# A change to a kernel

A Trainium2 kernel in raw Bass. Each change is traced through the code before it is run; then its result is given, and at the end why.

## The inputs

From the reference program:

~~~python
kernel_name = 'mk_gnn_ffn_d2_gnn_r8_5fb8da'
~~~

The reference program's inputs, by name, type and shape:

~~~text
x: float32 [6250, 256]
src: int32 [100000]
dst: int32 [100000]
L0_gnn_weight: float32 [256, 256]
L0_gnn_attn_l: float32 [4, 64]
L0_gnn_attn_r: float32 [4, 64]
L0_ffn_router_w1: float32 [256, 128]
L0_ffn_router_b1: float32 [128]
L0_ffn_router_w2: float32 [128, 6]
L0_ffn_router_b2: float32 [6]
L0_ffn_expert_w1: float32 [6, 256, 256]
L0_ffn_expert_b1: float32 [6, 256]
L0_ffn_expert_w2: float32 [6, 256, 256]
L0_ffn_expert_b2: float32 [6, 256]
L0_ffn_expert_w3: float32 [6, 256, 256]
L0_ffn_expert_b3: float32 [6, 256]
L1_gnn_W: float32 [256, 256]
L1_gnn_att_src: float32 [4, 64]
L1_gnn_att_dst: float32 [4, 64]
L1_gnn_bias: float32 [256]
L1_ffn_Wg: float32 [256, 8]
L1_ffn_bg: float32 [8]
L1_ffn_W1: float32 [8, 256, 1024]
L1_ffn_b1: float32 [8, 1024]
L1_ffn_W2: float32 [8, 1024, 256]
L1_ffn_b2: float32 [8, 256]
~~~

## The kernel

This version passes the check below. Parts that the changes do not touch are left out, as marked.

~~~python
import concourse.bass as bass
from concourse import mybir
from contextlib import ExitStack
F32 = mybir.dt.float32
I32 = mybir.dt.int32
F32R = mybir.dt.float32r
BF16 = mybir.dt.bfloat16
ALU = mybir.AluOpType
ACT = mybir.ActivationFunctionType
AX = mybir.AxisListType
P = 128
NODES, DIM = 6250, 256
EDGES = 100000
HEADS, CH = 4, 64
TILES = -(-NODES // P)
TAIL = NODES - (TILES - 1) * P
BODY = 7
TRIPS = TILES // BODY
# ... lines 19 to 21 left out
MT = 256
SUB = MT // P
E0, H0, R0 = 6, 256, 128
E1, H1 = 8, 1024
TO, WHICH, SHARE = DIM, DIM + 1, DIM + 3
WIDE = DIM + 5
NODEROWS = TILES * P
MAXT = -(-NODES // MT)
CAP = (MAXT + 1) * MT
NT = (2 * NODES) // MT + E1 + 2
BLANK = max(E0, E1) * CAP
DUMP = BLANK + MT
CHUNKS = (6, 6, 5)
OFFS = (0, 6 * P, 12 * P)
SE = sum(CHUNKS) * P
GRAN = 32
# ... lines 38 to 49 left out
def freed(eng, sem, n):
    eng.wait_ge(sem, n + 1)
class Chain:
    def __init__(self, eng, sem, base=0):
        self.eng, self.sem, self.base, self.n = eng, sem, base, 0
    def mark(self, ins):
        self.n += 1
        ins.then_inc(self.sem, 1)
    def settle(self):
        self.eng.wait_ge(self.sem, self.base + self.n)
    def link(self, ins):
        self.mark(ins)
        self.settle()
def gnn_moe(nc, out, x, src, dst, L0_gnn_weight, L0_gnn_attn_l, L0_gnn_attn_r, L0_ffn_router_w1, L0_ffn_router_b1, L0_ffn_router_w2, L0_ffn_router_b2, L0_ffn_expert_w1, L0_ffn_expert_b1, L0_ffn_expert_w2, L0_ffn_expert_b2, L0_ffn_expert_w3, L0_ffn_expert_b3, L1_gnn_W, L1_gnn_att_src, L1_gnn_att_dst, L1_gnn_bias, L1_ffn_Wg, L1_ffn_bg, L1_ffn_W1, L1_ffn_b1, L1_ffn_W2, L1_ffn_b2):
    with ExitStack() as whole:
        K = Shared()
        K.nc = nc
        def tools(stack, tag):
            def sb(name, shape, dt=F32):
                return stack.enter_context(nc.sbuf_tensor(f"{tag}_{name}", shape, dt))
# ... lines 70 to 75 left out
            def sem(name, software=False):
                if software:
                    return whole.enter_context(nc.semaphore(f"{tag}_{name}"))
                if len(used) == len(bank):
                    bank.append(whole.enter_context(nc.semaphore(f"phase{(K.phase - 1) % 2}_{len(bank)}")))
                used.append(bank[len(used)])
                return used[-1]
# ... lines 83 to 86 left out
        K.banks, K.phase, K.used = ([], []), 0, []
        K.clear_last = clear_last
        K.tools = tools
        sb, pb, sem = tools(whole, "g")
        def dram(name, shape, dt=F32):
            return nc.dram_tensor(name, shape, dt, kind="Internal").ap()
        K.T0 = dram("xt_ar", [TILES * P, DIM + 4])
        K.AL = dram("al", [TILES * P, 4])
# ... lines 95 to 101 stand in the diff
        K.RT = dram("tile_range", [TILES, 2])
        K.X = sb("x", [P, TILES, DIM])
        K.ident = sb("ident", [P, P])
        K.iota = sb("iota", [P, 512])
        K.pid = sb("pid", [P, 1])
        K.valid = sb("valid", [P, 1])
        K.valids = sb("valids", [P, TILES, 1])
        K.dump = sb("dump", [P, TILES, 2])
        K.vneg = sb("vneg", [P, 1])
        K.eps = sb("eps", [P, 1])
        K.tri = sb("tri", [P, P], BF16)
        K.ones = sb("ones", [P, P], BF16)
# ... lines 114 to 119 stand in the diff
        K.AD = sb("as_ad", [P, TILES, 8])
        K.dstI = sb("dst_first", [P, TILES], I32)
        K.srcI = sb("src_first", [P, TILES], I32)
        K.rawA = sb("raw_first", [P, KC * H1])
        K.rawL = sb("raw_last", [P, (H1 // P) * DIM])
        K.BA = sb("bias_hidden", [P, E1 * (H1 // P)])
        K.BL = sb("bias_last", [P, E1, DIM])
        K.weights = {"e0": Weights(K, "e0", sem, E0, H0, (L0_ffn_expert_w1, L0_ffn_expert_b1), (L0_ffn_expert_w3, L0_ffn_expert_b3),
                                   (L0_ffn_expert_w2, L0_ffn_expert_b2)),
                     "e1": Weights(K, "e1", sem, E1, H1, (L1_ffn_W1, L1_ffn_b1), (L1_ffn_W2, L1_ffn_b2))}
        setup(K, src, dst)
# ... lines 131 to 137 stand in the diff
        finish(K, out)
def setup(K, src, dst):
    nc = K.nc
# ... lines 141 to 146 stand in the diff
        padf = sb("padf", [P, SE // P])
# ... lines 148 to 151 left out
        ready = sem("ready")
        stored = sem("stored")
        with nc.Block() as block:
            @block.gpsimd
            def _(gp):
# ... lines 157 to 162 left out
                nc.gpsimd.affine_select(out=K.ident[:, :], in_=K.ident[:, :], compare_op=ALU.not_equal, fill=1.0,
                                        base=0, pattern=[[-1, P]], channel_multiplier=1).then_inc(made, 1)
                nc.gpsimd.affine_select(out=K.tri[:, :], in_=K.ones[:, :], compare_op=ALU.is_gt, fill=0.0,
                                        base=0, pattern=[[1, P]], channel_multiplier=-1).then_inc(made, 1)
            @block.vector
# ... lines 168 to 173 stand in the diff
                ch.mark(nc.vector.memset(K.srcI[:, TILES - 1:TILES], 0))
# ... lines 175 to 187 left out
                ch.link(nc.vector.tensor_copy(dflt[:, :], dload[:, :]))
# ... lines 189 to 200 stand in the diff
                    sp.dma_start(t[0:TAIL, TILES - 1:TILES], s[full:NODES].rearrange("(p o) -> p o", o=1)).then_inc(loaded, 16)
                sp.wait_ge(loaded, 16 * 4)
                K.clear_last(sp)
            @block.scalar
# ... lines 205 to 219 stand in the diff
        self.lo = sb("lo", [TILES, NGRAN])
# ... lines 221 to 223 left out
        self.last = sb("last", [TILES, 1])
# ... lines 225 to 235 left out
        K = self.K
# ... lines 237 to 241 left out
        K = self.K
# ... lines 243 to 248 left out
        nc, K = self.K.nc, self.K
        lo, hi, idx, first, last, span, cnt, cmp = self.lo, self.hi, self.idx, self.first, self.last, self.span, self.cnt, self.cmp
        ch = Chain(v, self.step)
# ... lines 252 to 269 left out
        nc, K = self.K.nc, self.K
        row, inc = self.row, self.inc
        ch = Chain(v, self.step, 13)
# ... lines 273 to 277 left out
def project(K, tag, pre, x=None, gat_weights=None, router=None, gate=None):
    nc = K.nc
    with ExitStack() as stack:
        sb, pb, sem = K.tools(stack, tag)
        routed = not gat_weights
        if pre == "load":
            edges = EdgeRanges(K, sb, sem)
            x_in = sem("x_in", software=True)
# ... lines 286 to 294 left out
        if gat_weights:
            att = sb("att", [P, 2, DIM])
            prod = sb("prod", [P, 2, DIM])
        else:
            bias = sb("bias", [P, NC])
            E = NC
            Y = sb("Y", [P, TILES, WIDE])
            token = sb("token", [P, TILES])
            pad = sb("pad", [P, 2, SUB, WIDE])
            lg = sb("lg", [P, BODY, E])
            p = sb("p", [P, BODY, E])
            c = [sb(f"c{k}", [P, BODY, E]) for k in range(2)]
            M = [sb(f"M{k}", [P, BODY, E]) for k in range(2)]
# ... lines 308 to 311 left out
            before = sb("before", [P, E], BF16)
# ... lines 313 to 319 stand in the diff
        if router:
# ... lines 321 to 327 stand in the diff
            left = sb("left", [P, BODY, 4])
            z = sb("z", [P, BODY, 4])
# ... lines 330 to 337 stand in the diff
        w_ready = sem("w_ready")
        gathered = [sem(f"gathered{j}", software=True) for j in range(BODY)] if pre == "attn0" else None
        rows_in = [sem(f"rows_in{b}") for b in range(2)]
        rows_used = sem("rows_used")
# ... lines 342 to 349 left out
        y_kept = sem("y_kept")
# ... lines 351 to 355 left out
        o_ready = sem("o_ready")
        stored = sem("stored")
        passed = sem("passed")
        og_free = sem("og_free")
        token_made = sem("token_made")
        consts = sem("consts")
        exp_in = sem("exp_in")
        exp_out = sem("exp_out")
# ... lines 364 to 369 stand in the diff
        count_in = sem("count_in")
        pad_made = sem("pad_made")
        ends_ready = sem("ends_ready")
        padded = sem("padded")
        lifts = (rows_used, o_ready, pT_ready, y_kept, pO_ready, yT_ready, rh_ready, og_free)
        if routed:
# ... lines 376 to 379 left out
            end = sb("end", [P, E])
# ... lines 381 to 387 left out
            final = sb("final", [P, 1])
# ... lines 389 to 395 stand in the diff
            ch.link(V.tensor_copy(cnt[:, :], pr[:, 0:E]))
            V.tensor_tensor(K.PADS[:, 0:E], cnt[:, :], region[:, :], ALU.add).then_inc(ends_ready, 1)
            ch.link(V.tensor_tensor(cmp[:, :, :], cnt[:, :].rearrange("p (e o) -> p e o", o=1).to_broadcast([P, E, MAXT]),
# ... lines 399 to 415 left out
            ch.mark(V.tensor_scalar(te[:, :, 1], te[:, :, 1], float(E * CAP), None, ALU.min))
            ch.mark(V.memset(te[:, 0:1, 2:3], 1.0))
# ... lines 418 to 431 stand in the diff
            @block.sync
            def _(sp):
                if gat_weights:
                    wd, first, second = gat_weights
# ... lines 436 to 439 left out
                elif router:
# ... lines 441 to 444 left out
                    sp.dma_start(bias[:, :], b2.partition_broadcast(P)).then_inc(w_in, 16)
                else:
                    wg, bg = gate
                    sp.dma_start(w[:, :, :], wg.rearrange("(k p) n -> p k n", p=P)).then_inc(w_in, 16)
                    sp.dma_start(bias[:, :], bg.partition_broadcast(P)).then_inc(w_in, 16)
                if gate:
                    K.weights["e1"].load_biases(sp)
# ... lines 452 to 470 stand in the diff
                    for e, r0 in enumerate([*ends, E * CAP]):
                        at = slice(r0, r0 + MT) if e == E else bass.ds(r0, MT)
                        sp.dma_start(K.XS[at, :].rearrange("(s p) d -> p s d", p=P), pad[:, e % 2, :, :]).then_inc(padded, 16)
                    sp.wait_ge(padded, 16 * (E + 1))
                def store(i):
                    r0, half = i * (BODY * P), (i % 2) * BODY
                    if not isinstance(i, int):
                        r0, half = sp.snap(r0), sp.snap(half)
                        rows, part = bass.ds(r0, BODY * P), bass.ds(half, BODY)
                    else:
                        rows, part = slice(r0, r0 + BODY * P), slice(half, half + BODY)
                    n_st = (i + 1) * (32 if pre == "load" else 16)
                    if not isinstance(i, int):
                        n_st = sp.snap(n_st)
# ... lines 485 to 490 left out
                    sp.wait_ge(stored, n_st)
                    sp.sem_inc(passed, 1)
                def free(i):
                    sp.wait_ge(o_ready, i * BODY + (BODY + 2) if isinstance(i, int) else sp.snap(i * BODY + (BODY + 2)))
                    sp.sem_inc(og_free, 1)
                if pre == "load":
                    with sp.Fori(0, TRIPS) as i:
# ... lines 498 to 504 stand in the diff
                        if i + 2 < TRIPS:
# ... lines 506 to 511 left out
            def _(gp):
                lift(gp, lifts)
# ... lines 514 to 520 stand in the diff
                        t = i * BODY + j
                        freed(gp, rows_used, max(0, t - BODY + 1))
                        gp.indirect_dma_start(rows[:, j, :], None, K.T0,
                                              bass.IndirectOffsetOnAxis(ap=K.dstI[:, t:t + 1], axis=0)).then_inc(gathered[j], 16)
                        gp.indirect_dma_start(left[:, j, :], None, K.AL,
                                              bass.IndirectOffsetOnAxis(ap=K.srcI[:, t:t + 1], axis=0)).then_inc(gathered[j], 16)
# ... lines 527 to 532 stand in the diff
                if pre == "load":
                    def load(i, to, rows):
                        gp.dma_start(to, rows.rearrange("(t p) d -> p t d", p=P)).then_inc(x_in, 16)
                        gp.wait_ge(x_in, i * 16 + 16)
# ... lines 537 to 542 left out
                    gp.dma_start(K.X[0:TAIL, TILES - 1, :], x[full:NODES, :]).then_inc(x_in, 16)
                    edges.turn(gp)
                    K.weights["e0"].load_first(gp)
# ... lines 546 to 557 stand in the diff
            @block.vector
            def _(v):
                if gat_weights:
                    ch = Chain(v, w_ready)
                    v.wait_ge(w_in, 16 * n_w)
                    for k in range(KC):
                        ch.link(nc.vector.tensor_tensor(prod[:, :, :], att[:, :, :],
                                                        w[:, k:k + 1, 0:DIM].to_broadcast([P, 2, DIM]), ALU.mult))
                        ch.link(nc.vector.tensor_reduce(w[:, k, DIM:DIM + 8],
                                                        prod[:, :, :].rearrange("p n (h c) -> p (n h) c", h=HEADS),
                                                        AX.X, ALU.add))
                if routed:
                    for part in (slice(0, TO), slice(TO + 1, WIDE)):
                        for e in range(2):
                            last = nc.vector.memset(pad[:, e, :, part], 0.0)
# ... lines 573 to 587 stand in the diff
                        v.sem_inc(passed, 1)
                    if pre == "attn0":
# ... lines 590 to 611 left out
                        for j in range(BODY):
                            Xt = K.X[:, tiles(t0 + j, 1), :].rearrange("p o (h c) -> p (o h) c", h=HEADS)
                            nc.vector.tensor_tensor(Xt, Xt, tmp[:, j:j + 1, :].to_broadcast([P, HEADS, CH]),
# ... lines 615 to 626 stand in the diff
                    ch.settle()
                    v.sem_inc(passed, 1)
# ... lines 629 to 632 left out
                def norm(i):
                    t0 = i * BODY
                    v.wait_ge(std_ready, i + 1)
                    nc.vector.reciprocal(rstd[:, :, :], std[:, :, :]).then_inc(rstd_ready, 1)
                    v.wait_ge(rstd_ready, i + 1)
                    freed(v, pT_ready, i * BODY)
                    if routed:
                        freed(v, y_kept, i * BODY)
# ... lines 641 to 647 stand in the diff
                    ch = Chain(v, place_chain, i * placing)
                    freed(v, pO_ready, i + 1)
                    V.tensor_tensor(lg[:, :, :], pO[0][:, 0:BODY * E].rearrange("p (t e) -> p t e", e=E),
                                    bias[:, :].rearrange("p (o e) -> p o e", o=1).to_broadcast([P, BODY, E]), ALU.add).then_inc(o_ready, 1)
# ... lines 652 to 656 left out
                    if router:
                        ch.link(V.tensor_reduce(r[:, :, :], lg[:, :, :], AX.X, ALU.max))
                        V.tensor_tensor(p[:, :, :], lg[:, :, :], r[:, :, :].to_broadcast(te), ALU.subtract).then_inc(exp_in, 1)
                        v.wait_ge(exp_out, i + 1)
                        ch.link(V.tensor_reduce(r[:, :, :], p[:, :, :], AX.X, ALU.add))
                        ch.link(V.reciprocal(r[:, :, :], r[:, :, :]))
# ... lines 663 to 678 stand in the diff
                    V.tensor_tensor(Mb[:, :, :], M[0][:, :, :], M[1][:, :, :], ALU.add).then_inc(masks, 1)
# ... lines 680 to 686 left out
                    for k in range(2):
# ... lines 688 to 701 stand in the diff
                    if routed:
# ... lines 703 to 707 left out
                update(1)
# ... lines 709 to 715 stand in the diff
                    with v.Fori(1, TRIPS - 3) as i:
# ... lines 717 to 719 left out
                trip(TRIPS - 1)
                if pre == "load":
# ... lines 722 to 727 stand in the diff
                    if pre == "attn0":
                        act.wait_ge(z_ready, i + 1)
                        nc.scalar.activation(z[:, :, :], z[:, :, :], ACT.Exp).then_inc(exps_done, 1)
                    act.wait_ge(stats_ready, i + 1)
                    nc.scalar.activation(std[:, :, :], mv[:, :, 1:2], ACT.Sqrt, bias=K.eps[:, 0:1]).then_inc(std_ready, 1)
# ... lines 733 to 736 left out
                with act.Fori(0, TRIPS) as i:
                    t0 = i * BODY
# ... lines 739 to 754 left out
                    for j in range(BODY):
# ... lines 756 to 758 left out
                        if not gat_weights:
                            nc.scalar.activation(Y[:, bass.ds(t0 + j, 1), 0:DIM].rearrange("p o d -> p (o d)"), yg[:, j, :],
                                                 ACT.Copy).then_inc(y_kept, 1)
                        if router:
                            if j:
# ... lines 764 to 770 stand in the diff
                            with act.If(i < TRIPS - 1):
                                deviations(i + 1)
                    if router:
                        hidden(BODY - 1)
                        act.wait_ge(exp_in, i + 1)
# ... lines 776 to 783 stand in the diff
                    pe.wait_ge(y_ready, i * BODY + j + 1)
# ... lines 785 to 842 left out
class Weights:
    def __init__(self, K, tag, sem, E, H, first, last, middle=None):
        HC = H // P
        self.nc = K.nc
        rows = {"a": DIM, "l": H, "m": H}
# ... lines 848 to 853 left out
        self.bias = {"a": K.BA[:, 0:E * HC], "l": K.BL[:, 0:E, :]}
# ... lines 855 to 863 left out
        w, rows = self.of[k]
# ... lines 865 to 880 left out
def experts(K, tag, E, H, func, deep):
    nc = K.nc
    HC = H // P
# ... lines 884 to 886 left out
    W = K.weights[tag]
    with ExitStack() as stack:
        sb, pb, sem = K.tools(stack, tag)
        def parts(name, shape):
            return [sb(f"{name}_{part}", shape, F32R) for part in ("high", "low")]
        WA = parts("WA", [P, KC, H])
        WM = parts("WM", [P, HC, H]) if deep else None
        WL = parts("WL", [P, HC, DIM])
        rawA, rawM, rawL = W.raw["a"], W.raw.get("m"), W.raw["l"]
        xs = [sb(f"xs{b}", [P, SUB, WIDE]) for b in range(2)]
        to_all = sb("to_all", [P, NT, SUB], I32)
        picked = sb("picked", [P, SUB, 2])
        share = sb("share", [P, NT, SUB])
        scaled = sb("scaled", [P, SUB, DIM])
        to = [sb(f"to{b}", [P, SUB], I32) for b in range(2)]
# ... lines 902 to 905 left out
        ob = [sb(f"ob{b}", [P, SUB, DIM]) for b in range(2)]
        pX = [pb(f"pX{b}", [P, KC, MT]) for b in range(2)]
        pH = [pb(f"pH{n}", [P, 512]) for n in range(4)]
        pO = [pb(f"pO{n}", [P, 512]) for n in range(2)]
# ... lines 910 to 913 left out
        x_in = [sem(f"x_in{b}") for b in range(2)]
        to_ready = sem("to_ready")
# ... lines 916 to 919 left out
        scaled_ready = sem("scaled_ready")
        f_ready, fh_ready, fl_ready = sem("f_ready"), sem("fh_ready"), sem("fl_ready")
        m_ready, mh_ready, ml_ready = sem("m_ready"), sem("mh_ready"), sem("ml_ready")
# ... lines 923 to 929 stand in the diff
# ... lines 930 to 932 left out
        def field(eng, t, c, top):
            at = slice(t, t + 1) if isinstance(t, int) else bass.ds(t, 1)
            return eng.value_load(K.TE[0:1, at, c:c + 1].rearrange("o a b -> o (a b)"), min_val=0, max_val=top)
        def expert(eng, t):
            return field(eng, t, 0, E - 1)
# ... lines 938 to 947 left out
        with nc.Block() as block:
            @block.gpsimd
            def _(gp):
                lift(gp, (wl_split, ob_free, ob_free))
                def landed(n):
                    for s in range(SUB):
                        gp.wait_ge(sent[s], n * 16)
                    gp.sem_inc(passed, 1)
                def scatter(t, b):
                    for s in range(SUB):
                        freed(gp, o_ready, t * SUB + (s + 1))
# ... lines 959 to 966 stand in the diff
                    with gp.If(e < E - 1):
                        W.load(gp, "a", e + 1)
                def next_middle(e):
                    freed(gp, wm_split, e + 1)
                    gp.sem_inc(passed, 1)
# ... lines 972 to 1022 left out
            def _(sp):
                def rows(i, b):
                    t = i * 2 + b
                    r0 = field(sp, t, 1, BLANK)
                    if not isinstance(i, int) or i > 0:
                        freed(sp, to_ready, t - 1)
                    sp.dma_start(xs[b][:, :, :], K.XS[bass.ds(r0, MT), :].rearrange("(s p) d -> p s d", p=P)).then_inc(x_in[b], 16)
                rows(0, 0)
                rows(0, 1)
                last = last_pair(sp)
                with sp.Fori(1, sp.snap(last + 1)) as i:
                    rows(i, 0)
# ... lines 1035 to 1039 left out
            def _(pe):
# ... lines 1041 to 1073 left out
                def final(t, b):
# ... lines 1075 to 1081 stand in the diff
                        for s in range(SUB):
                            last = product(pO[s][:, 0:DIM], [a[:, k, s * P:(s + 1) * P] for a in act_in],
                                           [w[:, k, :] for w in WL], k == 0, k == HC - 1)
                    last.then_inc(tile_done, 1)
# ... lines 1086 to 1108 left out
            def _(act):
# ... lines 1110 to 1141 left out
                def trip(i, b, begin, between, end):
# ... lines 1143 to 1154 left out
                    if between:
                        t = r + 1
                        used = (tile_done, 0) if isinstance(t, int) else (tile_done, t - 1)
                        units(t, (b + 1) % 2, mT, W.bias["m"], 2, m_ready, mh_ready, ml_ready, used)
# ... lines 1159 to 1165 stand in the diff
                lift(act, (scaled_ready,))
                act.wait_ge(W.biases, 16 * W.n_biases)
# ... lines 1168 to 1181 left out
            def _(v):
# ... lines 1183 to 1186 left out
                def lows(w, t):
                    e = 0 if isinstance(t, int) and t == 0 else expert(v, t)
                    raw, (high, low), high_done, split = (rawA, WA, wa_high, wa_split) if w == "a" else (rawM, WM, wm_high, wm_split)
                    for p in range(NP):
                        v.wait_ge(high_done, e * NP + (p + 1))
                        V.tensor_tensor(columns(low, p), columns(raw, p), columns(high, p), ALU.subtract).then_inc(split, 1)
                def units(t, b, to, base, h_done, l_done):
                    for u in range(HC):
# ... lines 1195 to 1203 stand in the diff
                    v.wait_ge(picked_ready, t + 1)
                    V.tensor_reduce(share[:, at, :].rearrange("p o s -> p (o s)").rearrange("p (s o) -> p s o", o=1),
                                    picked[:, :, :], AX.X, ALU.add).then_inc(share_ready, 1)
                    V.tensor_copy(to_all[:, at, :].rearrange("p o s -> p (o s)"), xs[b][:, :, TO]).then_inc(to_ready, 1)
                def o_out(t, b):
                    e = expert(v, t)
# ... lines 1210 to 1216 stand in the diff
                                               ALU.mult, ALU.add).then_inc(o_ready, 1)
                def trip(i, b, begin, between, end):
# ... lines 1219 to 1253 left out
def attention(K, bias_in):
    nc = K.nc
    J = range(len(CHUNKS))
    with ExitStack() as stack:
        sb, pb, sem = K.tools(stack, "at")
# ... lines 1259 to 1294 left out
        G = [sb(f"G{j}", [P, CHUNKS[j], DIM + 4]) for j in J]
# ... lines 1296 to 1301 left out
        bias = sb("bias", [P, DIM])
# ... lines 1303 to 1328 left out
        passed = sem("passed")
# ... lines 1330 to 1518 left out
        sb, pb, sem = K.tools(stack, "f")
        moved = [sem(f"moved{n}") for n in range(2)]
        part = (TILES - 1) // 2 * P
        def move(eng, a, rows, signal):
            eng.dma_start(out[a:a + rows * P, :].rearrange("(p r) d -> p r d", p=P),
                          K.XD[a:a + rows * P, :].rearrange("(p r) d -> p r d", p=P)).then_inc(signal, 16)
# ... lines 1525 to 1554 left out
~~~

## The check

Each version is built for the chip and then run in the instruction-level simulator with its race detector on. The run must end, and the outputs must be finite and agree with the reference within bounds. A version can fail by a data race, a semaphore race, a deadlock, NaN or inf, wrong values, a read of memory that it has not written, or a refusal by the build. The simulator fills memory that was never written with NaN and refuses most reads of bytes that still belong to an earlier tile.

## Change 1, to the kernel above

~~~diff
--- before.py
+++ after.py
@@ -95,7 +95,7 @@
         K.T1 = dram("h_as", [TILES * P, DIM + 4])
         K.XS = dram("slot_rows", [DUMP + 2 * P, WIDE])
         K.XD = dram("residual", [NODEROWS + 2 * MT, DIM])
-        K.XE = dram("second_sum", [NODEROWS + 2 * MT, DIM])
+        K.YS = dram("expert_out", [2 * NODEROWS + 2 * MT, DIM])
         K.SRCP = dram("src_padded", [EDGES + SE], I32)
         K.DSTP = dram("dst_padded", [EDGES + SE])
         K.GR = dram("granule_range", [2, NGRAN])
@@ -114,6 +114,7 @@
         K.onesf = sb("onesf", [P, max(TILES, NT)])
         K.POS = sb("slot_of", [P, TILES, 2], I32)
         K.TE = sb("slot_tiles", [P, NT, 3], I32)
+        K.WT = sb("weight_of", [P, TILES, 2])
         K.PADS = sb("pads", [P, E1], I32)
         K.LAST = sb("last_pair", [P, 1], I32)
         K.ET = sb("edge_steps", [1, TILES, 3], I32)
@@ -131,7 +132,7 @@
         project(K, "a0", "load", x=x, gat_weights=(L0_gnn_weight, L0_gnn_attn_r, L0_gnn_attn_l))
         project(K, "a1", "attn0", router=(L0_ffn_router_w1, L0_ffn_router_b1, L0_ffn_router_w2, L0_ffn_router_b2))
         experts(K, "e0", E0, H0, ACT.Relu, True)
-        project(K, "b0", "reload", gat_weights=(L1_gnn_W, L1_gnn_att_src, L1_gnn_att_dst))
+        project(K, "b0", "combine", gat_weights=(L1_gnn_W, L1_gnn_att_src, L1_gnn_att_dst))
         attention(K, L1_gnn_bias)
         project(K, "b1", None, gate=(L1_ffn_Wg, L1_ffn_bg))
         experts(K, "e1", E1, H1, ACT.Gelu, False)
@@ -141,6 +142,7 @@
     with ExitStack() as stack:
         sb, pb, sem = K.tools(stack, "s")
         vdump = sb("vdump", [P, 2])
+        zero = sb("zero", [P, DIM])
         dload = sb("dload", [EROWS, ECOLS], I32)
         dflt = sb("dflt", [EROWS, ECOLS])
         rng = sb("rng", [EROWS, 2, GPR])
@@ -168,6 +170,7 @@
             def _(v):
                 ch = Chain(v, ready)
                 ch.mark(nc.vector.memset(K.X[:, TILES - 1, :], 0.0))
+                ch.mark(nc.vector.memset(zero[:, :], 0.0))
                 ch.mark(nc.vector.memset(padf[:, :], -1.0))
                 ch.mark(nc.vector.memset(padi[:, :], 0))
                 ch.mark(nc.vector.memset(K.dstI[:, TILES - 1:TILES], 0))
@@ -189,12 +192,12 @@
                 gv = dflt[:, :].rearrange("p (g e) -> p g e", e=GRAN)
                 ch.mark(nc.vector.tensor_reduce(rng[:, 0, :], gv, AX.X, ALU.min))
                 ch.mark(nc.vector.tensor_reduce(rng[:, 1, :], gv, AX.X, ALU.max))
-                assert ch.n == 19
+                assert ch.n == 20
             @block.sync
             def _(sp):
                 sp.dma_start(dload[:, :], dst.rearrange("(p e) -> p e", p=EROWS)).then_inc(dst_in, 16)
                 full = (TILES - 1) * P
-                sp.wait_ge(ready, 5)
+                sp.wait_ge(ready, 6)
                 for t, s in ((K.dstI, dst), (K.srcI, src)):
                     sp.dma_start(t[:, 0:TILES - 1], s[0:full].rearrange("(t p) -> p t", p=P),
                                  allow_slow_non_contiguous=True).then_inc(loaded, 16)
@@ -205,15 +208,18 @@
             def _(act):
                 act.dma_start(K.SRCP[0:EDGES].rearrange("(p e) -> p e", p=EROWS),
                               src.rearrange("(p e) -> p e", p=EROWS)).then_inc(stored, 16)
-                act.wait_ge(ready, 5)
+                act.wait_ge(ready, 6)
                 act.dma_start(K.SRCP[EDGES:EDGES + SE].rearrange("(p e) -> p e", p=P), padi[:, :]).then_inc(stored, 16)
                 act.dma_start(K.DSTP[EDGES:EDGES + SE].rearrange("(p e) -> p e", p=P), padf[:, :]).then_inc(stored, 16)
-                act.wait_ge(ready, 17)
+                for k in range(2):
+                    a = k * NODEROWS + NODES
+                    act.dma_start(K.YS[a:(k + 1) * NODEROWS, :], zero[0:NODEROWS - NODES, :]).then_inc(stored, 16)
+                act.wait_ge(ready, 18)
                 act.dma_start(K.DSTP[0:EDGES].rearrange("(p e) -> p e", p=EROWS), dflt[:, :]).then_inc(stored, 16)
-                act.wait_ge(ready, 19)
+                act.wait_ge(ready, 20)
                 for k in range(2):
                     act.dma_start(K.GR[k, :].rearrange("(p g) -> p g", p=EROWS), rng[:, k, :]).then_inc(stored, 16)
-                act.wait_ge(stored, 16 * 6)
+                act.wait_ge(stored, 16 * 8)
 class EdgeRanges:
     def __init__(self, K, sb, sem):
         self.K = K
@@ -313,7 +319,7 @@
             here = sb("here", [P, E])
             rank = sb("rank", [P, BODY, E])
             pos = sb("pos", [P, BODY, 2])
-            top = sb("top", [P, BODY, 2])
+            top = sb("top", [P, BODY, 2]) if gate else None
             gap = sb("gap", [P, BODY, 1])
             share = sb("share", [P, BODY, 1])
             pr = pb("pr", [P, 512])
@@ -321,7 +327,6 @@
             w2 = sb("w2", [P, NC])
             rb1 = sb("rb1", [P, 1])
             rhT = sb("rhT", [P, BODY, P])
-            zeros = sb("zeros", [P, DIM])
             pR = [pb(f"pR{n}", [P, 512]) for n in range(2)]
         if pre == "attn0":
             rows = sb("rows", [P, BODY, DIM + 4])
@@ -330,8 +335,8 @@
             z1 = sb("z1", [P, BODY, 1])
             mix = sb("mix", [P, BODY, DIM])
             tmp = sb("tmp", [P, BODY, CH])
-        if pre == "reload":
-            second = sb("second", [P, 2 * BODY, DIM])
+        if pre == "combine":
+            rows = sb("rows", [P, 2, 2, BODY, DIM])
         pT = [pb(f"pT{n}", [P, 512]) for n in range(2)]
         pO = [pb(f"pO{n}", [P, 512]) for n in range(2)]
         w_in = sem("w_in")
@@ -364,6 +369,7 @@
         masks = sem("masks")
         ranks = sem("ranks")
         slots_ready = sem("slots_ready")
+        moved = sem("moved")
         gap_in = sem("gap_in")
         gap_out = sem("gap_out")
         sent = [sem(f"sent{k}", software=True) for k in range(2)] if routed else None
@@ -389,7 +395,10 @@
         def tables(ch):
             V = nc.vector
             v = ch.eng
+            WT = K.WT
             v.sem_inc(count_in, 1)
+            if router:
+                V.tensor_tensor(WT[:, :, 1:2], WT[:, :, 1:2], WT[:, :, 0:1], ALU.subtract).then_inc(exp_in, 1)
             ch.mark(V.tensor_scalar(kt[:, :], K.iota[:, 0:MAXT], float(MT), None, ALU.mult))
             ch.mark(V.tensor_scalar(tj[:, :], K.iota[:, 0:NT], float(MT), None, ALU.mult))
             v.wait_ge(ranks, TRIPS + 1)
@@ -418,14 +427,19 @@
             ch.mark(V.tensor_tensor(te[:, 1:NT, 2], te[:, 1:NT, 0], te[:, 0:NT - 1, 0], ALU.not_equal))
             ch.settle()
             ch.mark(V.tensor_copy(K.TE[:, :, :], te[:, :, :]))
+            if router:
+                v.wait_ge(exp_out, TRIPS + 1)
+                ch.link(V.tensor_scalar(WT[:, :, 0:1], WT[:, :, 1:2], 1.0, None, ALU.add))
+                ch.link(V.reciprocal(WT[:, :, 0:1], WT[:, :, 0:1]))
+                ch.mark(V.tensor_tensor(WT[:, :, 1:2], WT[:, :, 1:2], WT[:, :, 0:1], ALU.mult))
         n_w = 4 if gat_weights else (4 if router else 2)
         def load_results(sp, i):
             b = i % 2
             if i >= 2:
                 freed(sp, rows_used, i - 1)
-            at = slice(i * BODY * P, (i + 1) * BODY * P)
-            for to, sums in ((K.X[:, i * BODY:(i + 1) * BODY, :], K.XD), (second[:, b * BODY:(b + 1) * BODY, :], K.XE)):
-                sp.dma_start(to, sums[at, :].rearrange("(t p) d -> p t d", p=P)).then_inc(rows_in[b], 16)
+            for k in range(2):
+                a = i * (BODY * P) + k * NODEROWS
+                sp.dma_start(rows[:, b, k, :, :], K.YS[a:a + BODY * P, :].rearrange("(t p) d -> p t d", p=P)).then_inc(rows_in[b], 16)
         def tiles(t, n):
             return slice(t, t + n) if isinstance(t, int) else bass.ds(t, n)
         with nc.Block() as block:
@@ -452,19 +466,15 @@
                 if pre == "load":
                     K.weights["e0"].load_biases(sp)
                 if routed:
-                    sp.wait_ge(consts, 5 if router else 4)
-                    n_st = 32 if router else 16
-                    with sp.Fori(0, TRIPS) as i:
-                        r0 = sp.snap(i * (BODY * P))
-                        freed(sp, y_kept, i * BODY + BODY)
-                        sp.sem_inc(passed, 1)
-                        sp.dma_start(K.XD[bass.ds(r0, BODY * P), :].rearrange("(t p) c -> p t c", p=P),
-                                     K.X[:, bass.ds(i * BODY, BODY), :]).then_inc(stored, 16)
-                        if router:
-                            sp.dma_start(K.XE[bass.ds(r0, BODY * P), :].rearrange("(t p) c -> p t c", p=P),
-                                         zeros[:, :].rearrange("p (o d) -> p o d", o=1).to_broadcast([P, BODY, DIM])).then_inc(stored, 16)
-                        sp.wait_ge(stored, sp.snap(i * n_st + n_st))
-                        sp.sem_inc(passed, 1)
+                    if gate:
+                        with sp.Fori(0, TRIPS) as i:
+                            r0 = sp.snap(i * (BODY * P))
+                            freed(sp, y_kept, i * BODY + BODY)
+                            sp.sem_inc(passed, 1)
+                            sp.dma_start(K.XD[bass.ds(r0, BODY * P), :].rearrange("(t p) c -> p t c", p=P),
+                                         K.X[:, bass.ds(i * BODY, BODY), :]).then_inc(stored, 16)
+                            sp.wait_ge(stored, sp.snap(i * 16 + 16))
+                            sp.sem_inc(passed, 1)
                     sp.wait_ge(pad_made, 2)
                     sp.wait_ge(ends_ready, 1)
                     ends = [sp.value_load(K.PADS[0:1, e:e + 1], min_val=0, max_val=BLANK - MT) for e in range(E)]
@@ -498,7 +508,7 @@
                         store(i)
                         with sp.If(i < TRIPS - 1):
                             free(i)
-                if pre == "reload":
+                if pre == "combine":
                     load_results(sp, 0)
                     load_results(sp, 1)
                     for i in range(TRIPS):
@@ -514,7 +524,7 @@
                 if routed:
                     nc.gpsimd.iota(token[:, :], pattern=[[P, TILES]], base=0, channel_multiplier=1,
                                    allow_small_or_imprecise_dtypes=True).then_inc(token_made, 1)
-                    nc.gpsimd.iota(pad[:, :, :, TO].rearrange("p e s -> p (e s)"), pattern=[[P, 2 * SUB]], base=NODEROWS,
+                    nc.gpsimd.iota(pad[:, :, :, TO].rearrange("p e s -> p (e s)"), pattern=[[P, 2 * SUB]], base=2 * NODEROWS if router else NODEROWS,
                                    channel_multiplier=1, allow_small_or_imprecise_dtypes=True).then_inc(pad_made, 1)
                 def gather(i):
                     for j in range(BODY):
@@ -527,6 +537,8 @@
                 def scatter(i, k):
                     gp.wait_ge(slots_ready, i + 1)
                     freed(gp, y_kept, (i + 1) * BODY)
+                    if router and k == 1:
+                        gp.wait_ge(moved, i + 1)
                     for t in range(i * BODY, (i + 1) * BODY):
                         gp.indirect_dma_start(K.XS, bass.IndirectOffsetOnAxis(ap=K.POS[:, t, k:k + 1], axis=0),
                                               Y[:, t, :], None).then_inc(sent[k], 16)
@@ -546,12 +558,14 @@
                 if gate:
                     K.weights["e1"].load_first(gp)
                 late = 2 if pre == "attn0" else 0
-                for i in range(TRIPS + late):
+                for i in range(TRIPS + late + (1 if router else 0)):
                     if pre == "attn0" and i < TRIPS:
                         gather(i)
-                    if routed and i >= late:
+                    if routed and 0 <= i - late < TRIPS:
                         scatter(i - late, 0)
-                        scatter(i - late, 1)
+                    n = i - late - (1 if router else 0)
+                    if routed and 0 <= n < TRIPS:
+                        scatter(n, 1)
                 if routed:
                     for k in range(2):
                         gp.wait_ge(sent[k], 16 * TILES)
@@ -573,15 +587,13 @@
                     last.then_inc(pad_made, 1)
                     v.wait_ge(token_made, 1)
                     nc.vector.tensor_copy(Y[:, :, TO], token[:, :]).then_inc(consts, 1)
-                    if router:
-                        nc.vector.memset(zeros[:, :], 0.0).then_inc(consts, 1)
                     nc.vector.tensor_scalar(rev[:, :], K.iota[:, 0:E], -1.0, float(E), ALU.mult, ALU.add).then_inc(consts, 1)
                     nc.vector.tensor_scalar(region[:, :], K.iota[:, 0:E], float(CAP), None, ALU.mult).then_inc(consts, 1)
                     nc.vector.memset(before[:, :], 0.0).then_inc(consts, 1)
-                    v.wait_ge(consts, 5 if router else 4)
+                    v.wait_ge(consts, 4)
                 def update(i):
                     t0 = i * BODY
-                    per = {None: 0, "load": 0, "attn0": 6 + 2 * BODY, "reload": 0}[pre] + BODY
+                    per = {None: 0, "load": 0, "attn0": 6 + 2 * BODY, "combine": BODY}[pre] + BODY
                     ch = Chain(v, chain, i * per)
                     if pre == "load":
                         v.wait_ge(x_in, i * 16 + (32 if isinstance(i, int) and i == TRIPS - 1 else 16))
@@ -615,12 +627,16 @@
                                                     ALU.add).then_inc(rows_used, 1)
                         freed(v, rows_used, i * BODY + BODY)
                         v.sem_inc(passed, 1)
-                    if pre == "reload":
-                        v.wait_ge(rows_in[i % 2], i // 2 * 32 + 32)
-                        b = i % 2 * BODY
-                        Xt = K.X[:, t0:t0 + BODY, :]
+                    if pre == "combine":
                         V = nc.vector
-                        V.tensor_tensor(Xt, Xt, second[:, b:b + BODY, :], ALU.add).then_inc(rows_used, 1)
+                        b = i % 2
+                        v.wait_ge(rows_in[b], i // 2 * 32 + 32)
+                        for j in range(BODY):
+                            ch.mark(V.scalar_tensor_tensor(K.X[:, t0 + j, :], rows[:, b, 0, j, :], K.WT[:, t0 + j, 0:1], K.X[:, t0 + j, :], ALU.mult, ALU.add))
+                        ch.settle()
+                        for j in range(BODY):
+                            last = V.scalar_tensor_tensor(K.X[:, t0 + j, :], rows[:, b, 1, j, :], K.WT[:, t0 + j, 1:2], K.X[:, t0 + j, :], ALU.mult, ALU.add)
+                        last.then_inc(rows_used, 1)
                         freed(v, rows_used, i + 1)
                     for j in range(BODY):
                         ch.mark(nc.vector.bn_stats(stats[:, j, :], K.X[:, tiles(t0 + j, 1), :].rearrange("p o d -> p (o d)")))
@@ -641,7 +657,7 @@
                     for j in range(BODY):
                         nc.vector.tensor_scalar(yg[:, j, :], K.X[:, tiles(t0 + j, 1), :].rearrange("p o d -> p (o d)"),
                                                 mv[:, j, 0:1], rstd[:, j, :], ALU.subtract, ALU.mult).then_inc(y_ready, 1)
-                placing = 27 + (4 if router else 0)
+                placing = 25 if router else 27
                 def place(i):
                     V = nc.vector
                     t0 = i * BODY
@@ -663,16 +679,18 @@
                         ch.link(V.tensor_tensor(p[:, :, :], p[:, :, :], r[:, :, :].to_broadcast(te), ALU.mult))
                         val = p
                     for k in range(2):
-                        best = top[:, :, k:k + 1]
+                        best = top[:, :, k:k + 1] if gate else K.WT[:, tiles(t0, BODY), k:k + 1]
                         ch.link(V.tensor_reduce(best, val[:, :, :], AX.X, ALU.max))
                         ch.link(V.tensor_tensor(c[0][:, :, :], val[:, :, :], best.to_broadcast(te), ALU.is_equal))
                         ch.link(V.tensor_tensor(c[0][:, :, :], c[0][:, :, :], of_expert(rev), ALU.mult))
                         ch.link(V.tensor_reduce(r[:, :, :], c[0][:, :, :], AX.X, ALU.max))
-                        ch.mark(V.tensor_scalar(Y[:, tiles(t0, BODY), WHICH + k:WHICH + k + 1], r[:, :, :], -1.0, float(E), ALU.mult, ALU.add))
+                        if gate:
+                            ch.mark(V.tensor_scalar(Y[:, tiles(t0, BODY), WHICH + k:WHICH + k + 1], r[:, :, :], -1.0, float(E), ALU.mult, ALU.add))
                         ch.link(V.tensor_tensor(M[k][:, :, :], c[0][:, :, :], r[:, :, :].to_broadcast(te), ALU.is_equal))
                         if k == 0:
                             ch.link(V.scalar_tensor_tensor(val[:, :, :], M[0][:, :, :], -HUGE, val[:, :, :], ALU.mult, ALU.add))
-                    V.tensor_tensor(gap[:, :, :], top[:, :, 1:2], top[:, :, 0:1], ALU.subtract).then_inc(gap_in, 1)
+                    if gate:
+                        V.tensor_tensor(gap[:, :, :], top[:, :, 1:2], top[:, :, 0:1], ALU.subtract).then_inc(gap_in, 1)
                     for k in range(2):
                         ch.mark(V.tensor_tensor(M[k][:, :, :], M[k][:, :, :], K.valids[:, tiles(t0, BODY), :].to_broadcast(te), ALU.mult))
                     ch.settle()
@@ -688,14 +706,21 @@
                         ch.mark(V.tensor_reduce(pos[:, :, k:k + 1], c[k][:, :, :], AX.X, ALU.add))
                     ch.settle()
                     ch.link(V.tensor_tensor(pos[:, :, :], pos[:, :, :], K.dump[:, tiles(t0, BODY), :], ALU.add))
-                    v.wait_ge(gap_out, i + 1)
-                    ch.link(V.tensor_scalar(share[:, :, :], gap[:, :, :], 1.0, None, ALU.add))
-                    ch.link(V.reciprocal(share[:, :, :], share[:, :, :]))
-                    ch.mark(V.tensor_copy(Y[:, tiles(t0, BODY), SHARE:SHARE + 1], share[:, :, :]))
-                    ch.mark(V.tensor_tensor(Y[:, tiles(t0, BODY), SHARE + 1:SHARE + 2], gap[:, :, :], share[:, :, :], ALU.mult))
-                    ch.settle()
+                    if gate:
+                        v.wait_ge(gap_out, i + 1)
+                        ch.link(V.tensor_scalar(share[:, :, :], gap[:, :, :], 1.0, None, ALU.add))
+                        ch.link(V.reciprocal(share[:, :, :], share[:, :, :]))
+                        ch.mark(V.tensor_copy(Y[:, tiles(t0, BODY), SHARE:SHARE + 1], share[:, :, :]))
+                        ch.mark(V.tensor_tensor(Y[:, tiles(t0, BODY), SHARE + 1:SHARE + 2], gap[:, :, :], share[:, :, :], ALU.mult))
+                        ch.settle()
                     assert ch.n == placing, ch.n
+                    if router and (not isinstance(i, int) or i > 0):
+                        move(i - 1, t0 - BODY)
                     V.tensor_copy(K.POS[:, tiles(t0, BODY), :], pos[:, :, :]).then_inc(slots_ready, 1)
+                def move(i, t0):
+                    v.wait_ge(sent[0], i * (16 * BODY) + 16 * BODY)
+                    nc.vector.tensor_scalar(Y[:, tiles(t0, BODY), DIM:DIM + 1].rearrange("p t o -> p (t o)"), token[:, tiles(t0, BODY)],
+                                            float(NODEROWS), None, ALU.add).then_inc(moved, 1)
                 def trip(i):
                     if not isinstance(i, int) or i + 1 < TRIPS:
                         norm(i + 1)
@@ -709,7 +734,7 @@
                 trip(0)
                 if pre == "load":
                     edges.spans(v)
-                if pre == "reload":
+                if pre == "combine":
                     for i in range(1, TRIPS - 3):
                         trip(i)
                 else:
@@ -722,6 +747,8 @@
                     edges.table(v)
                 if routed:
                     tables(Chain(v, place_chain, TRIPS * placing))
+                if router:
+                    move(TRIPS - 1, (TRIPS - 1) * BODY)
             @block.scalar
             def _(act):
                 def deviations(i):
@@ -764,7 +791,7 @@
                                 hidden(j - 1)
                         elif j and gat_weights:
                             take(j - 1)
-                        if routed and j == BODY - 3:
+                        if gate and j == BODY - 3:
                             with act.If(i > 0):
                                 shares(i)
                         if j == BODY - 2:
@@ -776,8 +803,11 @@
                         nc.scalar.activation(p[:, :, :], p[:, :, :], ACT.Exp).then_inc(exp_out, 1)
                     elif gat_weights:
                         take(BODY - 1)
-                if routed:
+                if gate:
                     shares(TRIPS)
+                if router:
+                    act.wait_ge(exp_in, TRIPS + 1)
+                    nc.scalar.activation(K.WT[:, :, 1:2], K.WT[:, :, 1:2], ACT.Exp).then_inc(exp_out, 1)
             @block.tensor
             def _(pe):
                 def transpose(i, j):
@@ -923,7 +953,6 @@
         tile_done = sem("tile_done")
         o_ready = sem("o_ready")
         sent = [sem(f"sent{s}", software=True) for s in range(SUB)]
-        sums = (K.XD, K.XE) if deep else (K.XD, K.XD)
         passed = sem("passed")
         ob_free = sem("ob_free")
         def unit_done(eng, sem, g):
@@ -959,8 +988,11 @@
                         if not deep and s > 0:
                             gp.wait_ge(sent[s - 1], t * 16 + 16)
                         gp.sem_inc(passed, 1)
-                        gp.indirect_dma_start(sums[s], bass.IndirectOffsetOnAxis(ap=to[b][:, s:s + 1], axis=0),
-                                              ob[b][:, s, :], None, compute_op=ALU.add).then_inc(sent[s], 16)
+                        at = bass.IndirectOffsetOnAxis(ap=to[b][:, s:s + 1], axis=0)
+                        if deep:
+                            gp.indirect_dma_start(K.YS, at, ob[b][:, s, :], None).then_inc(sent[s], 16)
+                        else:
+                            gp.indirect_dma_start(K.XD, at, ob[b][:, s, :], None, compute_op=ALU.add).then_inc(sent[s], 16)
                 def next_first(e):
                     freed(gp, wa_split, (e + 1) * NP)
                     gp.sem_inc(passed, 1)
@@ -1075,7 +1107,7 @@
                     e = expert(pe, t)
                     act_in = (mT if deep else hT)[b]
                     unit_done(pe, ml_ready if deep else fl_ready, t * HC + (HC - 1))
-                    freed(pe, scaled_ready, t * SUB)
+                    freed(pe, o_ready if deep else scaled_ready, t * SUB)
                     for k in range(HC):
                         if k % (HC // NP) == 0:
                             freed(pe, wl_split, e * NP + (k // (HC // NP) + 1))
@@ -1159,7 +1191,7 @@
                     if between and begin:
                         with begins(act, r + 2):
                             highs("m", r + 2, None, m_ready)
-                    if end:
+                    if end and not deep:
                         scale(r)
                 act.sem_inc(fh_ready, RING)
                 act.sem_inc(mh_ready, RING)
@@ -1195,9 +1227,12 @@
                         unit_done(v, h_done, t * HC + u)
                         V.tensor_tensor(to[b][1][:, u, :], full[base + u % RING][:, :], to[b][0][:, u, :], ALU.subtract).then_inc(l_done, 1)
                 def shares(t, b):
-                    e = expert(v, t)
                     at = slice(t, t + 1) if isinstance(t, int) else bass.ds(t, 1)
                     freed(v, pX_ready, t + 1)
+                    if deep:
+                        V.tensor_copy(to_all[:, at, :].rearrange("p o s -> p (o s)"), xs[b][:, :, TO]).then_inc(to_ready, 1)
+                        return
+                    e = expert(v, t)
                     freed(v, share_ready, t)
                     V.scalar_tensor_tensor(picked[:, :, :], xs[b][:, :, WHICH:WHICH + 2], K.iota[:, bass.ds(e, 1)], xs[b][:, :, SHARE:SHARE + 2],
                                            ALU.is_equal, ALU.mult).then_inc(picked_ready, 1)
@@ -1210,7 +1245,13 @@
                     v.wait_ge(ob_free, t + 1)
                     freed(v, to_ready, t + 1)
                     V.tensor_copy(to[b][:, :], to_all[:, bass.ds(t, 1), :].rearrange("p o s -> p (o s)"))
+                    if deep:
+                        freed(v, tile_done, t + 1)
                     for s in range(SUB):
+                        if deep:
+                            V.tensor_tensor(ob[b][:, s, :], pO[s][:, 0:DIM], W.bias["l"][:, bass.ds(e, 1), :].rearrange("p o d -> p (o d)"),
+                                            ALU.add).then_inc(o_ready, 1)
+                            continue
                         freed(v, scaled_ready, t * SUB + (s + 1))
                         V.scalar_tensor_tensor(ob[b][:, s, :], W.bias["l"][:, bass.ds(e, 1), :].rearrange("p o d -> p (o d)"),
                                                share[:, bass.ds(t, 1), s:s + 1].rearrange("p o s -> p (o s)"), scaled[:, s, :],
~~~

### Trace

1. The hunks in order.
- `K.XE` goes; `K.YS` in DRAM has 2*NODEROWS+2*MT rows.
- SBUF gains `K.WT` [P,49,2]; b0 becomes "combine".
- setup: `zero`, one more mark, waits moved up by one, two YS tail stores, `stored` 6 to 8.
- project: `top` only for gate; `zeros` and `second` go; `rows` [P,2,2,7,256] and the semaphore `moved` arrive.
- `tables`: the WT subtract, exp and normalisation. `load_results` reads YS only.
- sync: the XD store stays for gate only; the `consts` wait goes.
- gpsimd: pad ids start at 2*NODEROWS, and the k=1 scatter runs one trip late behind `moved`.
- vector: `consts` 4, `per`, combine, `placing` 25, no WHICH/SHARE columns for router, `move`.
- scalar: no `shares` for router, one final Exp.
- experts, deep: plain scatter to YS, PE waits `o_ready`, no `scale`, vector adds the bias from PSUM.

2. Setup counts. Marks before the sync wait are K.X, zero, padf, padi, dstI, srcI: six, matching `sp.wait_ge(ready, 6)`. The later thresholds 17 and 19 become 18 and 20, and the assert becomes 20. Stores: SRCP two, DSTP two, YS two, GR two, giving 8*16. NODEROWS is 49*128 = 6272; the YS stores cover rows 6250..6271 and 12522..12543, 22 rows each from `zero[0:22]`. This closes.

3. Space. b0 trades `second`, 14*1024 = 14336 bytes, for `rows`, 28*1024 = 28672. b0 has no `Y`, which takes 49*261*4 = 51156 bytes in a1. a1 drops `zeros` (1024) and `top` (56) and gains WT (392). Other phases grow by 392 bytes, and their totals cannot be formed from the printed lines.

4. Chain counts in `place`. The router version had 27+4 = 31. It loses two WHICH marks, two share links and two share marks: 25, as set. Gate keeps 27. In combine, `per` is 7+7: seven first-term marks, then seven bn_stats marks. Chain bases agree.

5. Is WT handed correctly between engines? Each `best` reduction is `ch.link`, so all of WT is settled before `tables`. The subtract raises `exp_in` from 7 to 8. Scalar waits `exp_in, TRIPS + 1` = 8, exponentiates and raises `exp_out` to 8; vector waits 8 before the add and reciprocal, both linked. The last multiply is read only in b0, after the block. The values are 1/(1+g) and g/(1+g), as in the old share code. Closed.

6. Can `move` overwrite TO while the k=0 scatter reads it? `v.wait_ge(sent[0], i*(16*BODY) + 16*BODY)`: in place(1), move(0) waits 112; in place(3), move(2) waits 336; the last waits 784. Scatter(m,0) is issued only after `slots_ready` m+1, and vector raises that after move(m-1). So no later DMA can fill the count, and 112*m means every one landed. The shared-semaphore hazard in the Trainium skill's DMA page (two DMAs in flight on one count) does not arise. Scatter(m,1) waits `moved` m+1 and so sees token+6272.

7. Does this ordering deadlock? gp iterations: gather(2), scatter(0,0); gather(3), scatter(1,0), scatter(0,1); and so on. place(i) waits for scatter(i-1,0). That needs slots_ready i, already given, gather(i+1), whose rows were released by update(i), and y_kept for trip i-1, needed by pO anyway. The preceding scatter(i-3,1) needs move(i-3), given in place(i-2). The last k=1 scatter waits move(6) after `tables`, which waits only on ranks and exp_out. No cycle.

8. What does each routed row contain now? `Y[:, t, :]` is 261 wide and scattered whole. Columns 0..255 come from scalar and 256 from TO, but 257..260 (WHICH, SHARE) have no printed writer in a1 any more. The DMA therefore copies unwritten or stale SBUF columns into XS, and e0 loads them into `xs`. Deep `shares` reads only `xs[b][:, :, TO]` and returns; the old picked product, the printed reader of WHICH and SHARE, is skipped. No arithmetic reads the stale columns. Does a mere copy fail? Comparable evidence: pad rows of XD at NODEROWS and above have no printed writer, yet the passing code accumulates into them by DMA. That suggests unwritten bytes moved by DMA are tolerated, though in DRAM rather than SBUF. This stays a risk.

9. Scatter into YS. Pad ids run 12544 + 0..511, and YS has 13056 rows, so the bounds hold. Both halves of a tile write one tensor without a wait: do rows coincide? Real rows are token or token+6272, each once. Pads inside one 256-row window come from one pad block with ids 128*(2*(e%2)+s)+p, all distinct. Successive blank tiles repeat ids; `landed(n)` waits on both `sent`, but its calls are left out. The old accumulate into XD needed the same ordering between tiles, for real tokens too. Unordered plain indirect scatters with distinct rows already occur on XS.

10. Deep PSUM path. Vector waits `freed(v, tile_done, t + 1)`, then reads pO[0] and pO[1], raising `o_ready` twice. PE waits `freed(pe, o_ready, t*SUB)`: for t=1 both reads of tile 0 are done; for t=10, 20 of them plus the lift. Banks are never shared in time. tensor_tensor has one PSUM input, which is legal. Whether `tile_done` is lifted is in left-out lines; `used = (tile_done, t - 1)` beside the other released counts is consistent with it. Vector's o_out(t-1) belongs to the previous round, so PE waiting for it adds no visible cycle. scaled_ready keeps only its lift.

11. Combine. Vector waits rows_in[b] at 32, 64, 96, 128; each reuse of a half is loaded only after `rows_used` for trip i-2. The first seven products settle before the second seven read K.X. Only the last of those increments; vector completes in FIFO order and `freed(v, rows_used, i + 1)` precedes bn_stats. YS has every row 0..12543 written: valid tokens by e0, tails by setup. K.X persists in SBUF through e0, and no printed line there writes it. The operands both start at partition 0.

12. Removed XD store. The old XD store in a1 served only the e0 sums; b1 still stores K.X before e1 accumulates. The dropped `consts` wait guarded `zeros`; pads still wait on pad_made and ends_ready.

13. Weighing. Every count and ordering that can be formed closes. The riskiest new access is the copy of `Y` columns 257..260 with no writer; nothing computes on them, since deep `shares` returns after the TO copy. Next is the overwrite of TO, closed by the `sent[0]` wait. The forecast is a pass, with an uninitialised read as the main alternative.

Verdict before the run: it passes the check (chance of passing: 69 in 100).

### Result

The version read memory that it had not written, or went out of bounds.

~~~text
RuntimeError: Attempt to read data for sbuf tensor a1_Y (id: 66) accessed memory that's potentially conflicting with
  - a0_hi (line 69, 
~~~

## Trying a fix

Step 8 found it: the whole-row scatter of `a1_Y` reads columns 257 to 260, which the router no longer writes; the message, cut after `a0_hi (line 69,`, names an earlier tile's bytes. Writing the columns once keeps both `Y` and the rows of `XS` defined; `pad` already is.

~~~diff
--- before.py
+++ after.py
@@ -591,5 +591,7 @@
                     nc.vector.tensor_scalar(region[:, :], K.iota[:, 0:E], float(CAP), None, ALU.mult).then_inc(consts, 1)
                     nc.vector.memset(before[:, :], 0.0).then_inc(consts, 1)
-                    v.wait_ge(consts, 4)
+                    if router:
+                        nc.vector.memset(Y[:, :, WHICH:WIDE], 0.0).then_inc(consts, 1)
+                    v.wait_ge(consts, 5 if router else 4)
                 def update(i):
                     t0 = i * BODY
~~~

The memset covers columns 257 to 260 of all 49 tiles, and vector waits for its fifth `consts` mark before any `slots_ready`, so every scatter follows it. Scalar and `move` write other columns. No space is added and no printed wait reads `consts` elsewhere. What remains is a fault that the early stop hid, in the delayed scatters, the deep PSUM path or the combine, whose counts closed in the trace but rest partly on left-out lines. Chance of passing: 80 in 100.

The patched version passed the check.

The run confirms that defining columns 257 to 260 clears the refusal, and it shows no second fault; the patched version was not run on a chip. The patch cures the fault with one memset, complete before the first scatter, and gives up no part of the change. It still carries four columns of zeros in each routed row. Narrowing the router's `Y`, `pad` and slot rows, with the loads of those rows into `xs`, is another possible mend.

## Why change 1 failed

The check's own rule decides: it refuses most reads of bytes that still belong to an earlier tile, and it makes no exception for a copy. In the version before the change, the WHICH and SHARE writes, settled before `slots_ready`, covered the same four columns.

By the printed code, the stale columns would do no harm on a chip: they pass through `XS` into `xs`, and deep `shares` reads only `xs[b][:, :, TO]` before it returns. The memset therefore removes the read that the check refuses, and changes no value that the printed code computes with; other uses of `xs` are in left-out lines.

The trace in hindsight. Step 8 found the exact bytes, then excused them by the pad rows of `XD`: "unwritten bytes moved by DMA are tolerated". Those rows are in DRAM, as the step itself says, while the SBUF tensors of a1 reuse space freed by a0. The check's stated rule has no exemption for a copy, so that step's own list of writers gave the answer before the run. Step 13 repeated the error by treating "nothing computes on them" as enough.

The counts in steps 2, 4, 6 and 9 hold, and the patched version ran to a pass with them unchanged. Step 3 is wrong that the other phases grow by 392 bytes: setup also gains `zero`, another 1024 bytes in each partition. That slip played no part in the failure. The trace named no second fault, and the run showed none.

To carry over. When a change stops writing some columns of an SBUF tensor, list every read, DMA copies included, that still covers them: under this check a DMA copy of bytes left by an earlier phase's tensor fails even if nothing computes on them.
